# A change to a kernel

A Trainium2 kernel in raw Bass for eight cores. Each change is traced through the code before it is run; then its result is given, and at the end why.

## The inputs

From the reference program:

~~~python
kernel_name = 'mk_recurrent_d1_jaxref_1024_7e323f'
~~~

The reference program's inputs, by name, type and shape, before any split over the cores:

~~~text
L0_attn_inputs: float32 [8, 4096, 1024]
L0_attn_ln1_g: float32 [1024]
L0_attn_ln1_b: float32 [1024]
L0_attn_ln2_g: float32 [1024]
L0_attn_ln2_b: float32 [1024]
L0_attn_tm_mix_k: float32 [1024]
L0_attn_tm_mix_v: float32 [1024]
L0_attn_tm_mix_r: float32 [1024]
L0_attn_tm_Wk: float32 [1024, 1024]
L0_attn_tm_Wv: float32 [1024, 1024]
L0_attn_tm_Wr: float32 [1024, 1024]
L0_attn_time_decay: float32 [1024]
L0_attn_time_first: float32 [1024]
L0_attn_Wo: float32 [1024, 1024]
L0_attn_cm_mix_k: float32 [1024]
L0_attn_cm_mix_r: float32 [1024]
L0_attn_cm_Wk: float32 [1024, 4096]
L0_attn_cm_Wv: float32 [4096, 1024]
L0_attn_cm_Wr: float32 [1024, 1024]
L0_ffn_router_w: float32 [8, 1024]
L0_ffn_w1: float32 [8, 1024, 2048]
L0_ffn_w2: float32 [8, 2048, 1024]
~~~

## The kernel

This version passes the check below. Parts that the changes do not touch are left out, as marked.

~~~python
import contextlib
import numpy as np
import concourse.bass as bass
import concourse.mybir as mybir
from concourse.bass_utils import run_bass_kernel_spmd
F32 = mybir.dt.float32
BF16 = mybir.dt.bfloat16
I32 = mybir.dt.int32
U32 = mybir.dt.uint32
AF = mybir.ActivationFunctionType
ALU = mybir.AluOpType
AX = mybir.AxisListType
P = 128
T = 4096
E = 1024
F4 = 4096
FE = 2048
NE = 8
NT = T // P
C1 = 512
N1 = T // C1
C2 = 256
N2 = T // C2
NB = (2 * T + NE * 255) // 256
NSETS = 8
EPS_OUT = 1e-5
EPS_IN = 1e-3
FAR = 1e30
TINY = 1e-18
VECS = ("ln1g", "ln1b", "ln2g", "ln2b", "mixk", "mixv", "mixr", "cmixk", "cmixr", "tf", "td")
KB = 1024
class Count:
    def __init__(self):
        self.n = 0
    def up(self):
        self.n += 1
        return 1
def bank_plan():
    out = []
    wo = 0
    def project(nm, c, i):
        out.append(((nm, c, i), (0 if nm == "k" else 2) + i % 2))
    def transposes(c):
        for tt in range(4):
            out.append((("tr", c, tt), 6 + tt % 2))
    def gate(c, i):
        out.append((("r", c, i), 4 + (i + 2) % 4 if i >= 4 else 6 + i % 2))
    def mixed_v(c):
        for i in range(8):
            out.append((("mix", c, i), 6 + i % 2))
    def outputs(c, pair):
        for g in range(2 * pair, 2 * pair + 2):
            out.append((("wo", c, g), 4 + g % 2))
    transposes(0)
    out.append((("log", 0), 4))
    for c in range(N1):
        more, later = c + 1 < N1, c > 0
        for i in range(8):
            project("k", c, i)
            if i == 0:
                mixed_v(c)
            project("v", c, i)
            if c == 0 and i < 4:
                gate(0, 2 * i)
                gate(0, 2 * i + 1)
            if i == 0 and later or i == 2 and not later:
                out.append((("rank", c), 5))
            if later and i == 2:
                outputs(c - 1, 0)
            if later and i == 3:
                outputs(c - 1, 1)
            if more and i == 3:
                transposes(c + 1)
            if later and i == 4:
                outputs(c - 1, 2)
            if later and i == 5:
                outputs(c - 1, 3)
            if more and i == 5:
                gate(c + 1, 0)
                gate(c + 1, 1)
            if more and i == 6:
                out.append((("log", c + 1), 4))
            if more and i == 6:
                gate(c + 1, 2)
                gate(c + 1, 3)
            if more and i == 7:
                gate(c + 1, 4)
                gate(c + 1, 5)
                gate(c + 1, 6)
                gate(c + 1, 7)
    out.append((("count",), 7))
    for tt in range(2):
        out.append((("tr2", 0, tt), 3))
    for pair in range(4):
        outputs(N1 - 1, pair)
    def hidden(q, j):
        out.append((("cwk", q, j), j % 3))
    for g in range(4):
        out.append((("cwr", 0, g), 6 + g % 2))
    for q in range(N2):
        more = q + 1 < N2
        for j in range(16):
            hidden(q, j)
            if more and j in (13, 15):
                out.append((("tr2", q + 1, 0 if j == 13 else 1), 3))
        for g in range(4):
            out.append((("cwv", q, g), 4 + g % 2))
            if more and g > 0:
                out.append((("cwr", q + 1, g - 1), 6 + (g - 1) % 2))
        if more:
            out.append((("cwr", q + 1, 3), 7))
    for tt in range(2):
        out.append((("trx", 0, tt), 3))
    for b in range(NB):
        for j in range(8):
            out.append((("l1", b, j), j % 3))
        if b + 1 < NB:
            for tt in range(2):
                out.append((("trx", b + 1, tt), 3))
        for g in range(4):
            out.append((("l2", b, g), 4 + g))
    fill = {}
    count = [0] * 8
    for key, bank in out:
        fill[key] = (bank, count[bank])
        count[bank] += 1
    return fill
def flat(ap3):
    return ap3.rearrange("p a b -> p (a b)")
def rows3(ap, r0, rows):
    return ap[r0:r0 + rows, :].rearrange("(t p) e -> p t e", p=P)
def build_nc():
    nc = bass.Bass("TRN2", target_bir_lowering=False)
    def dram_in(name, shape):
        return nc.dram_tensor(name, shape, F32, kind="ExternalInput").ap()
    def dram_tmp(name, shape, dt):
        return nc.dram_tensor(name, shape, dt, kind="Internal").ap()
    x_in = dram_in("x", [T, E])
    vec_in = dram_in("vecs", [P, 152])
    w_in = {nm: dram_in(nm, [P, 8 * E]) for nm in ("Wr", "Wk", "Wv", "Wo", "cWr")}
    cwk_in = dram_in("cWk", [4, P, 8 * 1024])
    cwv_in = dram_in("cWv", [4, P, 8 * 1024])
    w1_in = dram_in("w1", [NE * P, 8 * FE])
    w2_in = dram_in("w2", [NE * P, 8 * FE])
    y = nc.dram_tensor("y", [T, E], F32, kind="ExternalOutput").ap()
    bcwr = dram_tmp("bcwr", [P, 8 * E], BF16)
    bcwk = dram_tmp("bcwk", [4, P, 8 * 1024], BF16)
    bcwv = dram_tmp("bcwv", [4, P, 8 * 1024], BF16)
    bw1 = dram_tmp("bw1", [NE * P, 8 * FE], BF16)
    bw2 = dram_tmp("bw2", [NE * P, 8 * FE], BF16)
    xn_b = dram_tmp("xn_b", [T, E], BF16)
    x1_f = dram_tmp("x1_f", [T, E], F32)
    s_f = dram_tmp("s_f", [T, E], F32)
    slots = dram_tmp("slots", [NB * 256, 1], I32)
    ys = dram_tmp("ys", [NB * 256, E], BF16)
    base = (nc.sbuf_base + 63) // 64 * 64
    def at(name, shape, dt, off):
        return nc.alloc_sbuf_tensor_at(name, shape, dt, offset=base + off)
    small_off = 200 * KB + 128
    small_end = nc.sbuf_usable_end - base
    def small(name, shape, dt):
        nonlocal small_off
        n = 1
        for d in shape[1:]:
            n *= d
        n *= 2 if dt == BF16 else 4
        t = at(name, shape, dt, small_off)
        small_off += (n + 31) // 32 * 32
        assert small_off <= small_end, (name, small_off, small_end)
        return t
    vecs = small("vecs_s", [P, 152], F32)
    vec = {nm: vecs[:, 8 * i:8 * i + 8] for i, nm in enumerate(VECS)}
    rwf = vecs[:, 88:152]
    mixes = {}
    for nm in ("r", "k", "v", "cr", "ck"):
        mixes[nm] = (small("ma_" + nm, [P, 8], F32), small("mb_" + nm, [P, 8], F32))
    om = small("om", [P, 8], F32)
    bmk = small("bmk", [P, 8], F32)
    eu = small("eu", [P, 8], F32)
    ew = small("ew", [P, 8], F32)
    epsv = small("epsv", [P, 4], F32)
    iden = small("iden", [P, P], BF16)
    upper = small("upper", [P, P], BF16)
    ones = small("ones", [P, P], BF16)
    rwT = small("rwT", [P, 8, NE], BF16)
    bnst = small("bnst", [P, 4, 2, 6], F32)
    ln1 = small("ln1", [P, 4], F32)
    ln2 = small("ln2", [P, 4], F32)
    rs = small("rs", [P, 4], F32)
    hs = small("hs", [P, 4], F32)
    ihs = small("ihs", [P, 4], F32)
# ... lines 192 to 229 left out
    W = {nm: at(nm + "_s", [P, 8, E], BF16, 16 * KB * i)
# ... lines 231 to 246 left out
    S = [at(f"S{i}", [P, 2, 514], F32, tmp_off + 16 * KB + 4128 * i) for i in range(2)]
# ... lines 248 to 272 left out
    ps = [nc.alloc_psum_tensor(f"ps{i}", [P, 512], F32) for i in range(8)]
    fill = bank_plan()
    with contextlib.ExitStack() as held:
        def sem(name):
            return held.enter_context(nc.semaphore(name))
# ... lines 278 to 313 left out
        def gpsimd_program(e):
# ... lines 315 to 341 left out
            for c in range(N1):
                e.wait_ge(xn_ok, 4 * (c + 1))
                e.dma_start(rows3(xn_b, c * C1, C1), xc[c % 3][:]).then_inc(xn_st[c % 3], 16)
                for half in range(2):
                    e.wait_ge(rk_ok, 8 * c + 1 + 4 * half)
                    if c < 2:
                        for dst, src, done in fixed[0:3] if c + half == 0 else fixed[1 + 4 * c + 2 * half:
                                                                                 3 + 4 * c + 2 * half]:
                            e.dma_start(dst, src).then_inc(done, 16)
# ... lines 351 to 382 left out
            for b in range(NB):
# ... lines 384 to 399 left out
                if b >= 1:
                    bk, nth = fill["l1", b - 1, 3]
                    e.wait_ge(full[bk], nth + 1)
                else:
                    bk, nth = fill["cwk", N2 - 1, 15]
                    e.wait_ge(full[bk], nth + 1)
# ... lines 406 to 434 left out
                    e.dma_start(xc[c][:, tt, :], x_in[r0:r0 + P, :]).then_inc(x_ld[c][tt], 16)
            for c in range(N1):
                for tt in range(5):
                    if tt < 4:
                        bk, nth = fill["wo", c, 2 * tt + 1]
                        e.wait_ge(free[bk], nth + 1)
                        r0 = c * C1 + tt * P
                        e.dma_start(x1_f[r0:r0 + P, :], xc[c % 3][:, tt, :]).then_inc(x1_st[c % 3][tt], 16)
                    if tt > 0 and c + 3 < N1:
                        r0 = (c + 3) * C1 + (tt - 1) * P
                        e.wait_ge(x1_st[c % 3][tt - 1], 16 * (c // 3 + 1))
                        e.dma_start(xc[c % 3][:, tt - 1, :], x_in[r0:r0 + P, :]
                                    ).then_inc(x_ld[c % 3][tt - 1], 16)
                if c == 5:
                    for tt in range(4):
                        e.wait_ge(x1_st[2][tt], 32)
                    for q in range(2):
                        for tt in range(2):
                            r0 = q * C2 + tt * P
                            e.dma_start(x2[q][:, tt, :], x1_f[r0:r0 + P, :]).then_inc(x2_ld[q][tt], 16)
                if c == 6:
                    e.wait_ge(cast_cwr, 16)
                    for tt in range(4):
                        e.wait_ge(x1_st[0][tt], 48)
                    e.dma_start(flat(cwr[:]), bcwr).then_inc(w_ld["cWr"], 16)
                    e.wait_ge(cast_cwk, 64)
                    for i, key in enumerate((("r", N1 - 1, 7), ("k", N1 - 1, 7), ("v", N1 - 1, 7),
                                             ("wo", N1 - 1, 7))):
                        bk, nth = fill[key]
                        e.wait_ge(full[bk], nth + 1)
                        e.dma_start(flat(cwk[i][:]), bcwk[i]).then_inc(cwk_ld[i], 16)
                    e.wait_ge(cast_cwv, 64)
                    for i in range(4):
                        e.dma_start(flat(cwv[i][:]), bcwv[i]).then_inc(cwv_ld[i], 16)
            for q in range(N2):
                for tt in range(2):
                    bk, nth = fill["cwv", q, 2 * tt + 1]
                    e.wait_ge(free[bk], nth + 1)
                    r0 = q * C2 + tt * P
                    e.dma_start(s_f[r0:r0 + P, :], x2[q % 2][:, tt, :]).then_inc(s_st[q % 2][tt], 16)
                    if q + 2 < N2:
                        c = (q + 2) // 2
                        e.wait_ge(s_st[q % 2][tt], 16 * (q // 2 + 1))
                        e.wait_ge(x1_st[c % 3][2 * (q % 2) + tt], 16 * (c // 3 + 1))
                        r0 += 2 * C2
                        e.dma_start(x2[q % 2][:, tt, :], x1_f[r0:r0 + P, :]).then_inc(x2_ld[q % 2][tt], 16)
            for i in range(2):
                for tt in range(2):
                    e.wait_ge(s_st[i][tt], 16 * (N2 // 2))
            for t in range(3):
                e.dma_start(cx[t][:], x_in[t * P:(t + 1) * P, :]).then_inc(cxs_ld[t], 16)
                e.dma_start(cs[t][:], s_f[t * P:(t + 1) * P, :]).then_inc(cxs_ld[t], 16)
            for b in range(NB):
                for g in range(4):
                    bk, nth = fill["l2", b, g]
                    e.wait_ge(free[bk], nth + 1)
                e.dma_start(rows3(ys, b * 256, 256), yo[b % 2][:]).then_inc(ys_st[b % 2], 16)
                if b == NB - 2:
                    for t in range(3, NSETS):
                        e.dma_start(cx[t][:], x_in[t * P:(t + 1) * P, :]).then_inc(cxs_ld[t], 16)
                        e.dma_start(cs[t][:], s_f[t * P:(t + 1) * P, :]).then_inc(cxs_ld[t], 16)
            for t in range(NT):
                i = t % NSETS
                e.wait_ge(y_ok, t + 1)
                e.dma_start(y[t * P:(t + 1) * P, :], cx[i][:]).then_inc(y_st[i], 16)
                if t + NSETS < NT:
                    r0 = (t + NSETS) * P
                    e.dma_start(cs[i][:], s_f[r0:r0 + P, :]).then_inc(cxs_ld[i], 16)
                if t >= 2 and t - 2 + NSETS < NT:
                    j = (t - 2) % NSETS
                    r0 = (t - 2 + NSETS) * P
                    e.wait_ge(y_st[j], 16 * ((t - 2) // NSETS + 1))
                    e.dma_start(cx[j][:], x_in[r0:r0 + P, :]).then_inc(cxs_ld[j], 16)
            for i in range(NSETS):
                e.wait_ge(y_st[i], 16 * (NT // NSETS))
        def tensor_program(e):
            def begin(key):
                bk, nth = fill[key]
                if nth:
                    e.wait_ge(free[bk], nth)
                return bk
            def transposes(key, src):
                bk = begin(key)
                psb = ps[bk][:].bitcast(BF16)
                for i in range(7):
                    e.transpose(psb[:, P * i:P * (i + 1)], src[:, P * i:P * (i + 1)], iden[:])
                e.transpose(psb[:, 896:1024], src[:, 896:1024], iden[:]).then_inc(full[bk], 1)
            def front_transposes(c):
                for tt in range(4):
                    e.wait_ge(hn_ok, 4 * c + tt + 1)
                    transposes(("tr", c, tt), hn[tt])
            def router_logits(c):
                for tt in range(2, 4):
                    bk, nth = fill["tr", c, tt]
                    e.wait_ge(free[bk], nth + 1)
                bk = begin(("log", c))
                for tt in range(4):
                    for kk in range(8):
                        m = e.matmul(ps[bk][:, NE * tt:NE * (tt + 1)],
                                     hT[c % 2][:, kk, 2 + P * tt:2 + P * (tt + 1)], rwT[:, kk, :],
                                     start=(kk == 0), stop=(kk == 7))
                m.then_inc(full[bk], 1)
            def router_ranks(c):
                e.wait_ge(hot_ok, c + 1)
                bk = begin(("rank", c))
                for tt in range(4):
                    out = ps[bk][:, NE * tt:NE * (tt + 1)]
                    e.matmul(out, ones[:], maccb[:], start=True, stop=False)
                    for t0 in range(tt):
                        e.matmul(out, ones[:], msum[:, t0, :], start=False, stop=False)
                    m = e.matmul(out, upper[:], msum[:, tt, :], start=False, stop=True)
                m.then_inc(full[bk], 1)
            def project(key, nm, c, i):
                bk = begin(key)
                for kk in range(8):
                    m = e.matmul(ps[bk][:], W["W" + nm][:, kk, P * i:P * (i + 1)], xm[nm][:, kk, :],
                                 start=(kk == 0), stop=(kk == 7))
                m.then_inc(full[bk], 1)
            def gate(c, i):
                project(("r", c, i), "r", c, i)
            def outputs(c, pair):
                e.wait_ge(rk_ok, 8 * (c + 1))
                for g in range(2 * pair, 2 * pair + 2):
                    tt, nh = g // 2, g % 2
                    bk = begin(("wo", c, g))
                    for kk in range(8):
                        m = e.matmul(ps[bk][:], rk[c % 2][:, kk, P * tt:P * (tt + 1)],
                                     W["Wo"][:, kk, 512 * nh:512 * (nh + 1)],
                                     start=(kk == 0), stop=(kk == 7))
                    m.then_inc(full[bk], 1)
            def mixed_v(c):
                if c == 0:
                    e.wait_ge(diag_ok, 1)
                for tt in range(2, 4):
                    bk, nth = fill["tr", c, tt]
                    e.wait_ge(free[bk], nth + 1)
                h = hT[c % 2]
                for i in range(8):
                    bk = begin(("mix", c, i))
                    e.matmul(ps[bk][:], dg[:, i, :], h[:, i, 1:513], start=True, stop=False)
                    e.matmul(ps[bk][:], dneg[:, i, :], h[:, i, 1:513], start=False, stop=False)
                    e.matmul(ps[bk][:], dpos[:, i, :], h[:, i, 2:514], start=False,
                             stop=True).then_inc(full[bk], 1)
                for i in range(6, 8):
                    bk, nth = fill["mix", c, i]
                    e.wait_ge(free[bk], nth + 1)
                if c == 0:
                    e.wait_ge(row0_ok, 1)
            e.wait_ge(iden_ok, 1)
            e.wait_ge(coef_ok, 1)
            front_transposes(0)
            router_logits(0)
            e.wait_ge(w_ld["Wk"], 16)
            e.wait_ge(w_ld["Wv"], 16)
            for c in range(N1):
                more, later = c + 1 < N1, c > 0
                for i in range(8):
                    e.wait_ge(xm_ok, 2 * c + 2)
                    project(("k", c, i), "k", c, i)
                    if i == 0:
                        mixed_v(c)
                    project(("v", c, i), "v", c, i)
                    if c == 0 and i < 4:
                        e.wait_ge(w_ld["Wr"], 16)
                        gate(0, 2 * i)
                        gate(0, 2 * i + 1)
                    if i == 0 and later or i == 2 and not later:
                        router_ranks(c)
                    if later and i == 2:
                        e.wait_ge(w_ld["Wo"], 16)
                        outputs(c - 1, 0)
                    if later and i == 3:
                        outputs(c - 1, 1)
                    if more and i == 3:
                        front_transposes(c + 1)
                    if later and i == 4:
                        outputs(c - 1, 2)
                    if later and i == 5:
                        outputs(c - 1, 3)
                    if more and i == 5:
                        e.wait_ge(xm_ok, 2 * c + 3)
                        gate(c + 1, 0)
                        gate(c + 1, 1)
                    if more and i == 6:
                        router_logits(c + 1)
                    if more and i == 6:
                        e.wait_ge(xm_ok, 2 * c + 3)
                        gate(c + 1, 2)
                        gate(c + 1, 3)
                    if more and i == 7:
                        e.wait_ge(xm_ok, 2 * c + 3)
                        gate(c + 1, 4)
                        gate(c + 1, 5)
                        gate(c + 1, 6)
                        gate(c + 1, 7)
            e.wait_ge(macc_ok, N1)
            bk = begin(("count",))
            e.matmul(ps[bk][:, 0:NE], ones[:], maccb[:], start=True, stop=True).then_inc(full[bk], 1)
            def front2(q, tt):
                e.wait_ge(hn2_ok, 2 * q + tt + 1)
                transposes(("tr2", q, tt), hn2[tt])
            def receptance(q, g):
                tt, nh = g // 2, g % 2
                e.wait_ge(xm2_ok, 2 * q + 1)
                bk = begin(("cwr", q, g))
                for kk in range(8):
                    m = e.matmul(ps[bk][:], xr2[:, kk, P * tt:P * (tt + 1)],
                                 cwr[:, kk, 512 * nh:512 * (nh + 1)], start=(kk == 0), stop=(kk == 7))
                m.then_inc(full[bk], 1)
            front2(0, 0)
            front2(0, 1)
            for pair in range(4):
                outputs(N1 - 1, pair)
            e.wait_ge(w_ld["cWr"], 16)
            for g in range(4):
                receptance(0, g)
            for q in range(N2):
                more = q + 1 < N2
                e.wait_ge(xm2_ok, 2 * q + 2)
                for j in range(16):
                    if q == 0 and j % 4 == 0:
                        e.wait_ge(cwk_ld[j // 4], 16)
                    bk = begin(("cwk", q, j))
                    for f in range(2):
                        col = P * ((2 * j + f) % 8)
                        for kk in range(8):
                            m = e.matmul(ps[bk][:, C2 * f:C2 * (f + 1)],
                                         cwk[j // 4][:, kk, col:col + P], xk2[:, kk, :],
                                         start=(kk == 0), stop=(kk == 7))
                    m.then_inc(full[bk], 1)
                    if more and j in (13, 15):
                        front2(q + 1, 0 if j == 13 else 1)
                for g in range(4):
                    tt, nh = g // 2, g % 2
                    bk = begin(("cwv", q, g))
                    for kk in range(32):
                        if g == 0 and kk % 2 == 0:
                            e.wait_ge(kc_ok, 16 * q + kk // 2 + 1)
                        if q == 0 and kk % 8 == 0:
                            e.wait_ge(cwv_ld[kk // 8], 16)
                        m = e.matmul(ps[bk][:], kc[:, kk, P * tt:P * (tt + 1)],
                                     cwv[kk // 8][:, kk % 8, 512 * nh:512 * (nh + 1)],
                                     start=(kk == 0), stop=(kk == 31))
                    m.then_inc(full[bk], 1)
                    if more and g > 0:
                        receptance(q + 1, g - 1)
                if more:
                    receptance(q + 1, 3)
            def slot_transposes(b):
                e.wait_ge(xg_ld[b % 2], 32 * (b // 2 + 1))
                for tt in range(2):
                    transposes(("trx", b, tt), xg[b % 2][:, tt, :])
            slot_transposes(0)
            for b in range(NB):
                i = b % 2
                use = 16 * (b // 2 + 1)
                bk3, nth3 = fill["trx", b, 1]
                e.wait_ge(free[bk3], nth3 + 1)
                for j in range(8):
                    if j == 0:
                        e.wait_ge(w1_ld[i], use)
                    bk = begin(("l1", b, j))
                    for f in range(2):
                        col = P * ((2 * j + f) % 4)
                        for kk in range(8):
                            m = e.matmul(ps[bk][:, 256 * f:256 * (f + 1)],
                                         w1s[i][:, j // 2, kk, col:col + P], xT[i][:, kk, :],
                                         start=(kk == 0), stop=(kk == 7))
                    m.then_inc(full[bk], 1)
                if b + 1 < NB:
                    slot_transposes(b + 1)
                for g in range(4):
                    begin(("l2", b, g))
                for kk in range(16):
                    if kk == 0:
                        e.wait_ge(w2_ld[i], use)
                    if kk % 2 == 0:
                        bk, nth = fill["l1", b, kk // 2]
                        e.wait_ge(free[bk], nth + 1)
                    for tt in range(2):
                        for nh in range(2):
                            m = e.matmul(ps[4 + 2 * tt + nh][:], he[:, kk, P * tt:P * (tt + 1)],
                                         w2s[i][:, kk, 512 * nh:512 * (nh + 1)],
                                         start=(kk == 0), stop=(kk == 15))
                            if kk == 15:
                                m.then_inc(full[4 + 2 * tt + nh], 1)
        def scalar_program(e):
            n = Count()
            e.wait_ge(vec_ld, 16)
            e.activation(ew[:], vec["td"], AF.Exp).then_inc(a_seq, n.up())
            e.wait_ge(a_seq, n.n)
            e.activation(ew[:], ew[:], AF.Exp, scale=-1.0).then_inc(a_seq, n.up())
            e.activation(eu[:], vec["tf"], AF.Exp).then_inc(decay_ok, 1)
            e.wait_ge(const_ok, 1)
            def means(c):
                for tt in range(4):
                    if c == 0:
                        e.wait_ge(x0_ld[tt], 16)
                    else:
                        e.wait_ge(x_ld[c % 3][tt], 16 * ((c if c % 3 else c - 3) // 3 + 1))
                        bk, nth = fill["tr", c - 1, tt]
                        e.wait_ge(full[bk], nth + 1)
                    e.activation(hn[tt][:], xc[c % 3][:, tt, :], AF.Identity,
                                 accum_out=xsum[:, tt:tt + 1]).then_inc(a_seq, n.up())
                if c > 0:
                    e.wait_ge(xn_ok, 4 * c)
                    e.wait_ge(nmh_ok, c)
                e.wait_ge(a_seq, n.n)
                e.activation(nmean[:], xsum[:], AF.Copy, scale=-1.0 / E).then_inc(a_seq, n.up())
            def deviations(c):
                e.wait_ge(a_seq, n.n)
                for tt in range(4):
                    e.activation(hn[tt][:], xc[c % 3][:, tt, :], AF.Square, bias=nmean[:, tt:tt + 1],
                                 accum_out=xvar[:, tt:tt + 1]).then_inc(a_seq, n.up())
            def rstd(c):
                e.wait_ge(const_ok, 1)
                e.wait_ge(a_seq, n.n)
                e.activation(ln1[:], xvar[:], AF.Ln, bias=epsv[:, 0:1], scale=1.0 / E).then_inc(a_seq, n.up())
                e.activation(ln2[:], xvar[:], AF.Ln, bias=epsv[:, 1:2],
                             scale=(1.0 + EPS_IN) / E).then_inc(a_seq, n.up())
                e.wait_ge(a_seq, n.n)
                e.activation(rs[:], ln1[:], AF.Exp, scale=-0.5).then_inc(a_seq, n.up())
                e.activation(hs[:], ln2[:], AF.Exp, scale=-0.5).then_inc(a_seq, n.up())
                e.activation(ihs[:], ln2[:], AF.Exp, scale=0.5).then_inc(rstd_ok, 1)
            def inner_rows(c):
                e.wait_ge(nmh_ok, c + 1)
                for tt in range(4):
                    e.activation(hn[tt][:], xc[c % 3][:, tt, :], AF.Identity,
                                 bias=nmh[:, tt:tt + 1], scale=hs[:, tt:tt + 1]).then_inc(hn_ok, 1)
            def rows(c):
                e.wait_ge(hn_ok, 4 * c + 4)
                for tt in range(4):
                    e.activation(xc[c % 3][:, tt, :], xc[c % 3][:, tt, :], AF.Identity,
                                 bias=nmr[:, tt:tt + 1], scale=rs[:, tt:tt + 1]).then_inc(xn_ok, 1)
            def columns(c):
                h = hT[c % 2]
                if c >= 2:
                    e.wait_ge(xm_ok, 2 * (c - 1))
                    bk, nth = fill["mix", c - 2, 7]
                    e.wait_ge(full[bk], nth + 1)
                    bk, nth = fill["log", c - 2]
                    e.wait_ge(full[bk], nth + 1)
                if c > 0:
                    bk, nth = fill["tr", c - 1, 3]
                    e.wait_ge(free[bk], nth + 1)
                    e.activation(h[:, :, 1:2], hT[(c - 1) % 2][:, :, 513:514],
                                 AF.Copy).then_inc(a_seq, n.up())
                for tt in range(4):
                    bk, nth = fill["tr", c, tt]
                    e.wait_ge(full[bk], nth + 1)
                    psb = ps[bk][:].bitcast(BF16).rearrange("p (i n) -> p i n", i=8)
                    e.activation(h[:, :, 2 + P * tt:2 + P * (tt + 1)], psb,
                                 AF.Copy).then_inc(free[bk], 1)
            def shifted(c, nm):
                for tt in range(2, 4):
                    bk, nth = fill["tr", c, tt]
                    e.wait_ge(free[bk], nth + 1)
                e.wait_ge(a_seq, n.n)
                if c == 0:
                    e.wait_ge(coef_ok, 1)
                if nm == "k" and c > 0:
                    bk, nth = fill["k", c - 1, 7]
                    e.wait_ge(full[bk], nth + 1)
                for i in range(8):
                    e.activation(xm[nm][:, i, :], hT[c % 2][:, i, 1:513], AF.Identity,
                                 bias=vec["ln1b"][:, i:i + 1],
                                 scale=mixes[nm][1][:, i:i + 1]).then_inc(tb_ok, 1)
            def mixed_v(c):
                for i in range(8):
                    bk, nth = fill["mix", c, i]
                    e.wait_ge(full[bk], nth + 1)
                    e.activation(xm["v"][:, i, :], ps[bk][:], AF.Identity,
                                 bias=vec["ln1b"][:, i:i + 1]).then_inc(free[bk], 1)
            def gate(c, i):
                if i == 0 and c >= 2:
                    bk, nth = fill["wo", c - 2, 7]
                    e.wait_ge(full[bk], nth + 1)
                bk, nth = fill["r", c, i]
                e.wait_ge(full[bk], nth + 1)
                e.activation(rk[c % 2][:, i, :], ps[bk][:], AF.Sigmoid).then_inc(free[bk], 1)
            def inverse(j):
                e.wait_ge(den_ok, j + 1)
                e.activation(ek[j % 3][:], ek[j % 3][:], AF.Ln).then_inc(a_seq, n.up())
                e.wait_ge(a_seq, n.n)
                e.activation(ek[j % 3][:], ek[j % 3][:], AF.Exp, scale=-1.0).then_inc(rec_ok, 1)
            means(0)
            deviations(0)
            rstd(0)
            inner_rows(0)
            columns(0)
            shifted(0, "r")
            shifted(0, "k")
            rows(0)
            for c in range(N1):
                new, old = ng[c % 2], ng[(c + 1) % 2]
                more = c + 1 < N1
                for i in range(8):
                    j = 8 * c + i
                    if i == 0 and j > 0:
                        inverse(j - 1)
                    if i == 0:
                        mixed_v(c)
                    if more and i == 2:
                        rstd(c + 1)
                    if more and i == 3:
                        columns(c + 1)
                    bk, nth = fill["k", c, i]
                    e.wait_ge(ng_ok, j + 1)
                    e.activation(esc[:, i:i + 1], old[:, i:i + 1], AF.Exp, bias=new[:, i:i + 1],
                                 scale=-1.0).then_inc(a_seq, n.up())
                    if j >= 3:
                        e.wait_ge(rk_ok, j - 2)
                    e.activation(ek[j % 3][:], ps[bk][:], AF.Exp,
                                 bias=new[:, i:i + 1]).then_inc(free[bk], 1)
                    if i > 0:
                        inverse(j - 1)
                    if c == 0 and i < 4:
                        gate(0, 2 * i)
                        gate(0, 2 * i + 1)
                    if c > 0 and i == 2:
                        e.wait_ge(bmax_ok, 2 * c)
                        e.activation(lnb[:, 4:8], lnb[:, 4:8], AF.Ln).then_inc(lnb_ok, 1)
                    if i == 6:
                        e.wait_ge(bmax_ok, 2 * c + 1)
                        e.activation(lnb[:, 0:4], lnb[:, 0:4], AF.Ln).then_inc(lnb_ok, 1)
                    if more and i == 0:
                        means(c + 1)
                    if more and i == 1:
                        deviations(c + 1)
                    if more and i == 2:
                        inner_rows(c + 1)
                    if more and i == 3:
                        shifted(c + 1, "r")
                    if more and i == 4:
                        rows(c + 1)
                    if more and i == 5:
                        gate(c + 1, 0)
                        gate(c + 1, 1)
                    if more and i == 6:
                        gate(c + 1, 2)
                        gate(c + 1, 3)
                    if more and i == 7:
                        shifted(c + 1, "k")
                        gate(c + 1, 4)
                        gate(c + 1, 5)
                        gate(c + 1, 6)
                        gate(c + 1, 7)
            inverse(8 * N1 - 1)
            def rstd2(q):
                e.wait_ge(stats2_ok, q + 1)
                e.activation(rs2[:].unsqueeze(2), mv2[:, :, 1:2], AF.Ln,
                             bias=epsv[:, 2:3]).then_inc(a_seq, n.up())
                e.wait_ge(a_seq, n.n)
                e.activation(rs2[:], rs2[:], AF.Exp, scale=-0.5).then_inc(rstd2_ok, 1)
            def columns2(q, tt):
                if q > 0 and tt == 0:
                    e.wait_ge(xm2_ok, 2 * q)
                    e.wait_ge(tb2_ok, 16 * q)
                    e.activation(hT2[:, :, 1:2], hT2[:, :, 257:258], AF.Copy).then_inc(a_seq, n.up())
                    e.wait_ge(a_seq, n.n)
                bk, nth = fill["tr2", q, tt]
                e.wait_ge(full[bk], nth + 1)
                psb = ps[bk][:].bitcast(BF16).rearrange("p (i n) -> p i n", i=8)
                e.activation(hT2[:, :, 2 + P * tt:2 + P * (tt + 1)], psb, AF.Copy).then_inc(free[bk], 1)
            def shifted2(q, nm):
                dst = xr2 if nm == "cr" else xk2
                bk, nth = fill["tr2", q, 1]
                e.wait_ge(free[bk], nth + 1)
                e.wait_ge(a_seq, n.n)
                for i in range(8):
                    e.activation(dst[:, i, :], hT2[:, i, 1:257], AF.Identity,
                                 bias=vec["ln2b"][:, i:i + 1],
                                 scale=mixes[nm][1][:, i:i + 1]).then_inc(tb2_ok, 1)
            def receptance(q, g):
                tt, nh = g // 2, g % 2
                if q > 0:
                    bk, nth = fill["cwv", q - 1, g]
                    e.wait_ge(free[bk], nth + 1)
                bk, nth = fill["cwr", q, g]
                e.wait_ge(full[bk], nth + 1)
                e.activation(rc[:, tt, 512 * nh:512 * (nh + 1)], ps[bk][:],
                             AF.Sigmoid).then_inc(free[bk], 1)
            rstd2(0)
            columns2(0, 0)
            columns2(0, 1)
            shifted2(0, "cr")
            shifted2(0, "ck")
            for g in range(4):
                receptance(0, g)
            e.wait_ge(dlt_ok, 1)
            e.activation(dl[:], dl[:], AF.Exp).then_inc(edl_ok, 1)
            for q in range(N2):
                more = q + 1 < N2
                for j in range(16):
                    f = 16 * q + j
                    bk, nth = fill["cwk", q, j]
                    e.wait_ge(full[bk], nth + 1)
                    if f >= 2:
                        e.wait_ge(kc_ok, f - 1)
                    e.activation(flat(rel[f % 2][:]), ps[bk][:], AF.Relu).then_inc(free[bk], 1)
                    if more and j == 9:
                        rstd2(q + 1)
                    if more and j == 14:
                        columns2(q + 1, 0)
                if more:
                    columns2(q + 1, 1)
                    shifted2(q + 1, "cr")
                    shifted2(q + 1, "ck")
                    for g in range(4):
                        receptance(q + 1, g)
            for b in range(NB):
                if b > 0:
                    bk, nth = fill["l2", b - 1, 3]
                    e.wait_ge(full[bk], nth + 1)
                for j in range(8):
                    bk, nth = fill["l1", b, j]
                    e.wait_ge(full[bk], nth + 1)
                    e.activation(flat(he[:, 2 * j:2 * j + 2, :]), ps[bk][:],
                                 AF.Gelu).then_inc(free[bk], 1)
            for t in range(NT):
                e.wait_ge(z_ok, t + 1)
                e.activation(cz[t % 2][:], cz[t % 2][:], AF.Silu).then_inc(silu_ok, 1)
        def vector_program(e):
            n = Count()
            e.wait_ge(vec_ld, 16)
            e.memset(epsv[:, 0:1], EPS_OUT).then_inc(v_seq, n.up())
            e.memset(epsv[:, 1:2], EPS_OUT * EPS_IN).then_inc(v_seq, n.up())
            e.memset(epsv[:, 2:3], EPS_IN).then_inc(v_seq, n.up())
            e.memset(hT[0][:, :, 0:2], 0.0).then_inc(v_seq, n.up())
            e.memset(carry[:], 0.0).then_inc(v_seq, n.up())
            e.memset(ng[1][:], FAR).then_inc(v_seq, n.up())
            e.memset(nmeff[:], FAR).then_inc(v_seq, n.up())
# ... lines 967 to 977 left out
            for i in range(8):
# ... lines 979 to 983 left out
                if i == 7:
                    r.then_inc(diag_ok, 1)
                else:
                    r.then_inc(v_seq, n.up())
            def scales(c):
                e.wait_ge(rstd_ok, c + 1)
                if c > 0:
                    e.wait_ge(xn_ok, 4 * c)
                e.tensor_tensor(nmh[:], nmean[:], hs[:], ALU.mult).then_inc(v_seq, n.up())
                e.tensor_tensor(nmr[:], nmean[:], rs[:], ALU.mult).then_inc(v_seq, n.up())
                e.wait_ge(v_seq, n.n)
                e.tensor_tensor(rat[:, 4 * c:4 * c + 4], rs[:], ihs[:], ALU.mult).then_inc(nmh_ok, 1)
            def mixed(c, nm):
# ... lines 997 to 999 left out
                for i in range(8):
# ... lines 1001 to 1003 left out
                    if i == 7 and c > 0:
                        r.then_inc(xm_ok, 1)
                    else:
                        r.then_inc(v_seq, n.up())
                if c == 0:
# ... lines 1009 to 1011 left out
            def first_row(nm, done):
                e.tensor_tensor(om[:].unsqueeze(2), hT[0][:, :, 2:3], mixes[nm][0][:].unsqueeze(2),
                                ALU.mult).then_inc(v_seq, n.up())
                e.tensor_tensor(bmk[:], vec["ln1b"], vec["mix" + nm], ALU.mult).then_inc(v_seq, n.up())
                e.wait_ge(v_seq, n.n)
                e.tensor_tensor(xm[nm][:, :, 0:1], om[:].unsqueeze(2), bmk[:].unsqueeze(2),
                                ALU.add).then_inc(done, 1)
            def guard(j):
                c, i = j // 8, j % 8
                bk, nth = fill["k", c, i]
                e.wait_ge(full[bk], nth + 1)
                e.tensor_reduce(ngc[:, i:i + 1], ps[bk][:], AX.X, ALU.max,
                                negate=True).then_inc(v_seq, n.up())
                e.wait_ge(v_seq, n.n)
                e.tensor_tensor(ng[c % 2][:, i:i + 1], ngc[:, i:i + 1], nmeff[:, i:i + 1],
                                ALU.min).then_inc(ng_ok, 1)
# ... lines 1028 to 1053 left out
            def gated(j):
                c, i = j // 8, j % 8
                p = j % 2
                e.wait_ge(rec_ok, j + 1)
                e.tensor_tensor(ekv[p][:], ekv[p][:], ek[j % 3][:], ALU.mult).then_inc(v_seq, n.up())
                bk, nth = fill["r", c, i]
                e.wait_ge(free[bk], nth + 1)
                e.wait_ge(v_seq, n.n)
                e.tensor_tensor(rk[c % 2][:, i, :], ekv[p][:], rk[c % 2][:, i, :],
                                ALU.mult).then_inc(rk_ok, 1)
            def tail_scale(c, h):
                cols = slice(4 * h, 4 * h + 4)
                e.wait_ge(v_seq, n.n)
                e.tensor_scalar(lnb[:, cols].unsqueeze(2), carry[:, cols, 1:2], TINY, None,
                                ALU.max).then_inc(bmax_ok, 1)
            def effective(c, h):
                cols = slice(4 * h, 4 * h + 4)
                e.wait_ge(lnb_ok, 2 * c + h + 1)
                e.tensor_tensor(nmeff[:, cols], ng[c % 2][:, cols], lnb[:, cols],
                                ALU.subtract).then_inc(v_seq, n.up())
            def residual(c, pair):
                if pair == 0:
                    e.wait_ge(xn_st[c % 3], 16 * (c // 3 + 1))
                for g in range(2 * pair, 2 * pair + 2):
                    tt, nh = g // 2, g % 2
                    bk, nth = fill["wo", c, g]
                    e.wait_ge(full[bk], nth + 1)
                    dst = xc[c % 3][:, tt, 512 * nh:512 * (nh + 1)]
                    e.tensor_tensor(dst, dst, ps[bk][:], ALU.add).then_inc(free[bk], 1)
# ... lines 1083 to 1129 left out
            for c in range(N1):
                for i in range(8):
                    j = 8 * c + i
                    if i == 0:
# ... lines 1134 to 1136 left out
                        guard(j)
                    else:
                        guard(j)
                        sums(j - 1)
# ... lines 1141 to 1172 left out
            def stats2(q, tt):
                e.wait_ge(x2_ld[q % 2][tt], 16 * (q // 2 + 1))
                for h in range(2):
                    e.bn_stats(bnst[:, tt, h, :],
                               x2[q % 2][:, tt, 512 * h:512 * (h + 1)]).then_inc(v_seq, n.up())
                e.wait_ge(v_seq, n.n)
                r = e.bn_aggr(mv2[:, tt, :], bnst[:, tt, :, :])
                if tt == 1:
                    r.then_inc(stats2_ok, 1)
                else:
                    r.then_inc(v_seq, n.up())
            def rows2(q):
                e.wait_ge(rstd2_ok, q + 1)
                if q == 0:
                    bk, nth = fill["tr", N1 - 1, 3]
                    e.wait_ge(full[bk], nth + 1)
                    e.memset(hT2[:, :, 0:2], 0.0).then_inc(v_seq, n.up())
                for tt in range(2):
                    if q > 0:
                        bk, nth = fill["tr2", q - 1, tt]
                        e.wait_ge(full[bk], nth + 1)
                    e.tensor_scalar(hn2[tt][:], x2[q % 2][:, tt, :], mv2[:, tt, 0:1], rs2[:, tt:tt + 1],
                                    ALU.subtract, ALU.mult).then_inc(hn2_ok, 1)
            def mixed2(q, nm):
                dst, at0, src = (xr2, 16 * q, "cmixr") if nm == "cr" else (xk2, 16 * q + 8, "cmixk")
                ma, mb = mixes[nm]
                for i in range(8):
# ... lines 1200 to 1202 left out
                    if i == 7 and q > 0:
                        r.then_inc(xm2_ok, 1)
                    else:
                        r.then_inc(v_seq, n.up())
                if q == 0:
# ... lines 1208 to 1215 left out
            def squares(q, j):
                f = 16 * q + j
                if j == 0 and q == 0:
                    for tt in range(4):
                        e.wait_ge(x1_st[1][tt], 48)
                elif j == 0:
                    bk, nth = fill["cwv", q - 1, 3]
                    e.wait_ge(full[bk], nth + 1)
                bk, nth = fill["cwk", q, j]
                e.wait_ge(free[bk], nth + 1)
                e.tensor_tensor(kc[:, 2 * j:2 * j + 2, :], rel[f % 2][:], rel[f % 2][:],
                                ALU.mult).then_inc(kc_ok, 1)
            def mixed_out(q, g):
                tt, nh = g // 2, g % 2
                bk, nth = fill["cwr", q, g]
                e.wait_ge(free[bk], nth + 1)
                bk, nth = fill["cwv", q, g]
                e.wait_ge(full[bk], nth + 1)
                e.tensor_tensor(ps[bk][:], ps[bk][:], rc[:, tt, 512 * nh:512 * (nh + 1)],
                                ALU.mult).then_inc(v_seq, n.up())
                dst = x2[q % 2][:, tt, 512 * nh:512 * (nh + 1)]
                e.wait_ge(v_seq, n.n)
                e.tensor_tensor(dst, dst, ps[bk][:], ALU.add).then_inc(free[bk], 1)
# ... lines 1239 to 1290 left out
            def token_weights():
                e.wait_ge(edl_ok, 1)
                e.tensor_scalar(rat[:], dl[:], 1.0, None, ALU.add).then_inc(v_seq, n.up())
                e.wait_ge(v_seq, n.n)
                e.reciprocal(rat[:], rat[:]).then_inc(v_seq, n.up())
                e.wait_ge(v_seq, n.n)
                e.tensor_copy(rank[:, :, 0:1], rat[:].unsqueeze(2)).then_inc(v_seq, n.up())
                e.tensor_tensor(rank[:, :, 1:2], rat[:].unsqueeze(2), dl[:].unsqueeze(2),
                                ALU.mult).then_inc(v_seq, n.up())
# ... lines 1300 to 1327 left out
            def slot_columns(b):
                if b >= 2:
                    bk, nth = fill["l1", b - 2, 7]
                    e.wait_ge(full[bk], nth + 1)
                for tt in range(2):
                    bk, nth = fill["trx", b, tt]
                    e.wait_ge(full[bk], nth + 1)
                    psb = ps[bk][:].bitcast(BF16).rearrange("p (i n) -> p i n", i=8)
                    e.tensor_copy(xT[b % 2][:, :, P * tt:P * (tt + 1)], psb).then_inc(free[bk], 1)
# ... lines 1337 to 1347 left out
            def combined(t):
                i = t % NSETS
                e.wait_ge(cxs_ld[i], 32 * (t // NSETS + 1))
                e.wait_ge(silu_ok, t + 1)
                e.tensor_tensor(cs[i][:], cs[i][:], cz[t % 2][:], ALU.mult).then_inc(v_seq, n.up())
                e.wait_ge(v_seq, n.n)
                e.tensor_tensor(cx[i][:], cx[i][:], cs[i][:], ALU.add).then_inc(y_ok, 1)
# ... lines 1355 to 1373 left out
_NC_CACHE = None
def by_partition(w):
    k = w.shape[0] // P
    return np.ascontiguousarray(w.reshape(k, P, -1).transpose(1, 0, 2).reshape(P, -1))
def kernel(**inputs):
    global _NC_CACHE
    if _NC_CACHE is None:
        _NC_CACHE = build_nc()
    nc = _NC_CACHE
    def arr(name):
        return np.asarray(inputs[name], np.float32)
# ... lines 1385 to 1410 left out
~~~

## The check

Each version is built for the chip and then run in the instruction-level simulator with its race detector on. The run must end, and the outputs must be finite and agree with the reference within bounds. A version can fail by a data race, a semaphore race, a deadlock, NaN or inf, wrong values, a read of memory that it has not written, or a refusal by the build. The simulator fills memory that was never written with NaN and refuses most reads of bytes that still belong to an earlier tile.

## Change 1, to the kernel above

~~~diff
--- before.py
+++ after.py
@@ -45,8 +45,8 @@
             out.append((("tr", c, tt), 6 + tt % 2))
     def gate(c, i):
         out.append((("r", c, i), 4 + (i + 2) % 4 if i >= 4 else 6 + i % 2))
-    def mixed_v(c):
-        for i in range(8):
+    def mixed_v(c, lo, hi):
+        for i in range(lo, hi):
             out.append((("mix", c, i), 6 + i % 2))
     def outputs(c, pair):
         for g in range(2 * pair, 2 * pair + 2):
@@ -56,9 +56,12 @@
     for c in range(N1):
         more, later = c + 1 < N1, c > 0
         for i in range(8):
-            project("k", c, i)
+            if i != 1:
+                project("k", c, i)
             if i == 0:
-                mixed_v(c)
+                mixed_v(c, 0, 4)
+                project("k", c, 1)
+                mixed_v(c, 4, 8)
             project("v", c, i)
             if c == 0 and i < 4:
                 gate(0, 2 * i)
@@ -562,19 +565,20 @@
                                      W["Wo"][:, kk, 512 * nh:512 * (nh + 1)],
                                      start=(kk == 0), stop=(kk == 7))
                     m.then_inc(full[bk], 1)
-            def mixed_v(c):
+            def mixed_v(c, lo, hi):
                 if c == 0:
                     e.wait_ge(diag_ok, 1)
                 for tt in range(2, 4):
                     bk, nth = fill["tr", c, tt]
                     e.wait_ge(free[bk], nth + 1)
                 h = hT[c % 2]
-                for i in range(8):
+                for i in range(lo, hi):
                     bk = begin(("mix", c, i))
                     e.matmul(ps[bk][:], dg[:, i, :], h[:, i, 1:513], start=True, stop=False)
                     e.matmul(ps[bk][:], dneg[:, i, :], h[:, i, 1:513], start=False, stop=False)
                     e.matmul(ps[bk][:], dpos[:, i, :], h[:, i, 2:514], start=False,
                              stop=True).then_inc(full[bk], 1)
+            def rows_v_ready(c):
                 for i in range(6, 8):
                     bk, nth = fill["mix", c, i]
                     e.wait_ge(free[bk], nth + 1)
@@ -590,9 +594,13 @@
                 more, later = c + 1 < N1, c > 0
                 for i in range(8):
                     e.wait_ge(xm_ok, 2 * c + 2)
-                    project(("k", c, i), "k", c, i)
+                    if i != 1:
+                        project(("k", c, i), "k", c, i)
                     if i == 0:
-                        mixed_v(c)
+                        mixed_v(c, 0, 4)
+                        project(("k", c, 1), "k", c, 1)
+                        mixed_v(c, 4, 8)
+                        rows_v_ready(c)
                     project(("v", c, i), "v", c, i)
                     if c == 0 and i < 4:
                         e.wait_ge(w_ld["Wr"], 16)
@@ -799,8 +807,8 @@
                     e.activation(xm[nm][:, i, :], hT[c % 2][:, i, 1:513], AF.Identity,
                                  bias=vec["ln1b"][:, i:i + 1],
                                  scale=mixes[nm][1][:, i:i + 1]).then_inc(tb_ok, 1)
-            def mixed_v(c):
-                for i in range(8):
+            def mixed_v(c, lo, hi):
+                for i in range(lo, hi):
                     bk, nth = fill["mix", c, i]
                     e.wait_ge(full[bk], nth + 1)
                     e.activation(xm["v"][:, i, :], ps[bk][:], AF.Identity,
@@ -833,7 +841,9 @@
                     if i == 0 and j > 0:
                         inverse(j - 1)
                     if i == 0:
-                        mixed_v(c)
+                        mixed_v(c, 0, 4)
+                    if i == 1:
+                        mixed_v(c, 4, 8)
                     if more and i == 2:
                         rstd(c + 1)
                     if more and i == 3:
~~~

### Trace

1. Hunks in the diff's order.
 - `bank_plan`: `mixed_v(c, lo, hi)` covers part of the range.
 - The plan's loop appends k0, mix 0-3, k1, mix 4-7, v0, and omits `project("k", c, 1)` at i = 1. This touches banks 0/1, 6/7 and the fill indices.
 - Tensor `mixed_v` gets `lo, hi`. Its closing waits on mix 6 and 7, and on `row0_ok`, move to `rows_v_ready(c)`.
 - The tensor loop issues k0, mix 0-3, k1, mix 4-7, `rows_v_ready(c)`, v0.
 - Scalar `mixed_v` gets `lo, hi`.
 - The scalar loop evacuates mix 0-3 at i = 0 and mix 4-7 at i = 1. It touches `xm["v"]` and `free[6]`, `free[7]`.

2. Does the plan still list each bank's fills in tensor issue order? The plan's order at c = 0 is tr 0-3 on banks 6, 7, 6, 7, then log on 4, k0 on 0, mix 0-3 on 6, 7, 6, 7, k1 on 1, mix 4-7 on 6, 7, 6, 7, v0 on 2, r0 on 6, r1 on 7. The tensor loop issues the same sequence. k1 is alone on bank 1 at that point, with nth = 0, so `begin` makes no wait at c = 0. At i = 1 both loops skip k1, and at i = 2 they resume with k2 on bank 0. In bank 0 the order k0, k2, k4, k6 is unchanged, and in bank 1 k1 still precedes k3. The numbering agrees.

3. Numbers for bank 6 at c = 0: tr0 has nth 0, tr2 has 1, mix0 has 2, mix2 has 3, mix4 has 4, mix6 has 5, r0 has 6. Bank 7 likewise: tr1 0, tr3 1, mix1 2, mix3 3, mix5 4, mix7 5, r1 6.

4. Is k1's operand ready when it is issued early? It reads `xm["k"]` and `W["Wk"]`. `e.wait_ge(xm_ok, 2 * c + 2)` at i = 0 precedes it on the same queue, and it is the very threshold that i = 1 uses; `w_ld["Wk"]` was waited for before the loop. That read is covered.

5. Does v0 still see the whole of `xm["v"]`? `rows_v_ready(c)` waits for the frees of mix 6 and mix 7. The scalar engine drains mix 0-7 in order on a strict FIFO queue, and mix 6 and 7 are the last on each bank. `free[6]` reaching 6 counts every evacuation on bank 6, and bank 7 is the same. The read is ordered, provided those increments can arrive.

6. Can they arrive? The scalar queue must be walked at c = 0, i = 0. `if i == 0: mixed_v(c, 0, 4)` waits for mix 0-3 in turn and increments `free[6]` and `free[7]` twice each. `columns(0)` had put each at 2, so both reach 4.

7. Next on the scalar queue at i = 0 come `e.wait_ge(ng_ok, j + 1)`, that is 1, then the esc activation, then `ek[0]` from bank 0. `guard(0)` supplies `ng_ok` after k0's `full[0]`; k0 is already issued, ahead of the mix products. `if i > 0: inverse(j - 1)` does not run at i = 0.

8. Then comes `if c == 0 and i < 4:` with `gate(0, 2 * i)`, so `gate(0, 0)` runs at i = 0. It performs `bk, nth = fill["r", c, i]` and `e.wait_ge(full[bk], nth + 1)`. By step 3 this is `full[6] >= 7`. In the new order this wait stands ahead of `mixed_v(c, 4, 8)`, which comes only at i = 1.

9. Who raises `full[6]` to 7? Tensor increments: tr0, tr2, mix0, mix2, mix4, mix6, r0. The seventh is r0 itself, issued by the tensor loop's `gate(0, 2 * i)` after `project("v", 0, 0)`, which comes after `rows_v_ready(0)`.

10. Tensor queue at c = 0: k0 and mix 0-3 are issued. k1 is issued on bank 1 with no wait. mix4's `begin` waits for `free[6] >= 4`, which step 6 supplies, so mix4 is issued and `full[6]` becomes 5. mix5 does the same on bank 7. mix6's `begin` waits for `free[6] >= 5`.

11. Who gives the fifth `free[6]`? Only the evacuation of mix4: `e.activation(xm["v"][:, i, :], ps[bk][:], ...).then_inc(free[bk], 1)` in the scalar `mixed_v(0, 4, 8)`. That sits behind `gate(0, 0)` on the scalar queue.

12. Could another engine increment `free[6]` at this moment? By the plan, bank 6 carries only tr, mix, r, cwr and l2 fills. The tr, mix and r frees come from scalar `columns`, `mixed_v` and `gate`; cwr and l2 come much later. Vector's frees in this phase concern other banks: log on 4, rank on 5, k and v on 0-3, wo on 4 and 5. The left-out `sums`, `ranks` and `routes` lines cannot stand in for mix4's evacuation without breaking the plan's own counting.

13. The cycle is closed. The scalar engine waits in `gate(0, 0)` for `full[6] >= 7`; the tensor engine waits in mix6's `begin` for `free[6] >= 5`; that free lies behind the gate in scalar order. PE's reorder window cannot help: the Trainium skill's TensorE page says only LDWEIGHTS is pulled ahead, while MATMULs stay in program order, and its PSUM page describes the ScalarE queue as strict FIFO.

14. Did the old order have this cycle? There the scalar engine drained all eight mix fills before `gate(0, 0)`, so `rows_v_ready`'s waits could be met, v0 was issued, then r0. The passing code is therefore consistent with the counts above, and the move to i = 1 creates the cycle.

15. Remaining places, for c ≥ 1. At i = 0 the scalar engine has no gate of the same chunk; `means(c + 1)` stands between the two halves and waits on transposes of chunk c, already issued, and on loads of chunk c + 1. At i = 1 `mixed_v(c, 4, 8)` precedes the `ng_ok` wait for k1, and k1 is issued before mix4 on the tensor engine. For c = 7 no `means` runs. No second cycle shows there, but chunk 0 must pass first.

16. Weighing. Banks, indices and operand readiness check out, and nothing before chunk 0's first gate shows a race or a bad read. The finding is certain on every schedule, since it rests on two in-order queues and two counts: scalar at `full[6] >= 7`, tensor at `free[6] >= 5`. The forecast is a deadlock in chunk 0, with no output reached.

Verdict before the run: it deadlocks (chance of passing: 2 in 100).

### Result

The version deadlocked.

~~~text
DeadlockException: Deadlock detected!
simulate(): machine quiescent with 5 timeline(s) still parked — deadlock:
  Core 0: DVE waits for ACT, ACT waits for DVE.
  Core 0: DVE is stuck at I-5368 (EventSemaphore, just before kernel.py:1023): bank_free6 (Sem114) is 4 and must be >= 6. ACT I-1767 (Activation, kernel.py:822) would add 1, but comes 4 instructions after I-1763, where ACT is stuck; 138 more instructions would add to it.
  Core 0: ACT is stuck at I-1763 (EventSemaphore, just before kernel.py:853): ng_ok (Sem190) is 0 and must be >= 1. DVE I-5399 (TensorTensor, kernel.py:1036) would add 1, but comes 31 instructions after I-5368, where DVE is stuck; 63 more instructions would add to it.
  Core 0: PL is stuck at I-870 (EventSemaphore, just before kernel.py:353): rk_ok (Sem193) is 0 and must be >= 1. DVE I-5438 (TensorTensor, kernel.py:1072) would add 1, but comes 70 instructions after I-5368, where DVE is stuck; 63 more instructions would add to it.
  Core 0: SP is stuck at I-210 (EventSemaphore, just before kernel.py:445): bank_free5 (Sem113) is 0 and must be >= 5. ACT I-1855 (Activation, kernel.py:822) would add 1, but comes 92 instructions after I-1763, where ACT is stuck; 118 more instructions would add to it.
  Core 0: PE is stuck at I-10213 (EventSemaphore, just before kernel.py:577): bank_free6 (Sem114) is 4 and must be >= 5. ACT I-1767 (Activation, kernel.py:822) would add 1, but comes 4 instructions after I-1763, where ACT is stuck; 138 more instructions would add to it.
~~~

## Trying a fix

In chunk 0, ACT parks before guard(0) has raised `ng_ok` to 1. DVE, which would raise it, parks just before `first_row`'s line 1023, needing `bank_free6` >= 6. Bank 6 has two transposes and mix 0, 2 evacuated, hence 4; mix 4 and 6 make 6. That DVE wait is in left-out code, likely guarding row 0 of `xm["v"]`. The new `if i == 1:` puts both evacuations behind ACT's `ng_ok` wait, closing the ring. PE's mix6 needs `bank_free6` >= 5, also behind it. The trace assumed that guard(0) was free to run; its ring at `gate(0, 0)` would come next. A repair can evacuate all eight mix fills before chunk 0's `ng_ok` wait, which cures both rings. Later chunks have neither wait at i = 0, so their split can stay.

~~~diff
--- before.py
+++ after.py
@@ -842,6 +842,6 @@
                         inverse(j - 1)
                     if i == 0:
-                        mixed_v(c, 0, 4)
-                    if i == 1:
+                        mixed_v(c, 0, 8 if c == 0 else 4)
+                    if i == 1 and c > 0:
                         mixed_v(c, 4, 8)
                     if more and i == 2:
~~~

ACT's chunk 0 order becomes the passing one, so `bank_free6` reaches 6, `first_row` and guard(0) run, and r0 follows v0. Fill numbers do not move. The risk is a left-out DVE wait in later chunks that needs mix 4-7 before guard(8c). The printed `means(c + 1)` looks safe: its load follows the free of wo(c-2, 7), which PE already awaited for r(c, 7) on bank 5. A pass is likely. Chance of passing: 90 in 100.

The patched version passed the check.

The pass confirms that the new scalar order clears the stall; the patched version was not run on a chip. It cures the fault and gives up the scalar split in chunk 0; the tensor queue keeps k1 between the two halves there. "Later chunks have neither wait at i = 0" is false of the `ng_ok` wait: `e.wait_ge(ng_ok, j + 1)` runs in each chunk. The gate is absent there and, likely, DVE's wait, which the try guessed from left-out lines.

## Why change 1 failed

The rule, from the code: a wait cannot stand ahead, on the same in-order queue, of the increments that it needs indirectly. Before the change the scalar queue drained all eight mix fills ahead of chunk 0's first guard wait and first gate. These are executed waits, so a chip would hang too (not run); the Trainium skill's "Debugging Trainium Hangs" page names unsatisfiable semaphore waits as a cause.

The trace in hindsight. The forecast of a deadlock was right, and so was the blamed move, but the reported blocking wait was not the one named.

Steps 9 to 11 hold: PE's `free[6] >= 5` is confirmed, and the evacuation of mix4 is what could satisfy it.

Step 7 is false at "`guard(0)` supplies `ng_ok` after k0's `full[0]`": DVE stops before `guard(0)`, and `ng_ok` stays 0. The step assumed an order on the vector queue that rested on left-out lines.

Step 13's "The scalar engine waits in `gate(0, 0)` for `full[6] >= 7`" is false for this run: ACT is stuck four instructions before the gate's activation, at `ng_ok`. Step 16 repeats it with "scalar at `full[6] >= 7`"; the message's cycle is ACT and DVE. The gate cycle follows from the code but was not reached, and the patched version has neither.

Step 12 is false in one detail: it lists k among Vector's frees, but the printed scalar `e.activation(ek[j % 3][:], ps[bk][:], AF.Exp, ...)` increments `free` for k's banks. Its conclusion about bank 6 does not depend on that.

The pass bears out step 15's conclusion for the later chunks, whose split the patched version keeps. The step's list of what stands between the two halves leaves out the `ng_ok` wait at i = 0, the kind of wait that stopped ACT in chunk 0.

To carry over. When part of a drain loop moves later on an in-order queue, list every wait it now stands behind, and for each one follow the raising engine's queue back to see whether it needs the moved increments, with the first chunk's extra gates and row fixes included.
